# A change to a kernel

A Trainium2 kernel in raw Bass. Each change is traced through the code before it is run; then its result is given, and at the end why.

## The kernel

This version passes the check below. Parts that the changes do not touch are left out, as marked.

~~~python
from contextlib import ExitStack
import numpy as np
import concourse.bass as bass
from concourse import mybir
ALU = mybir.AluOpType
ACT = mybir.ActivationFunctionType
AX = mybir.AxisListType
F32 = mybir.dt.float32
BF16 = mybir.dt.bfloat16
I32 = mybir.dt.int32
I16 = mybir.dt.int16
U32 = mybir.dt.uint32
P = 128
EPS = 1e-5
# ... lines 15 to 18 left out
class Steps:
    def __init__(self, eng, sem):
        self.eng, self.sem, self.n, self.i, self.per, self.start = eng, sem, 0, None, 0, 0
    def enter(self, i, per):
        self.i, self.per, self.start = i, per, self.n
    def leave(self, times):
        assert self.n - self.start == self.per, (self.n - self.start, self.per)
        self.n = self.start + self.per * times
        self.i = None
    def put(self, ins):
        ins.then_inc(self.sem, 1)
        self.n += 1
        return self.n
    def need(self, n=None):
        n = self.n if n is None else n
        self.eng.wait_ge(self.sem, n if self.i is None else self.i * self.per + n)
# ... lines 35 to 41 stand in the diff
    DC = D // P
    E1 = NB
    E2 = W1.shape[1]
    H2 = W1.shape[3]
    HC2 = H2 // P
    NTILE = NT // P
    GR = wgT.shape[0]
    JS = P // NB
    JU = JS // 2
    PU = P // 2
    NCH = -(-((S + E1 * (JU - 1)) // JU) // 2)
    NCH = -(-NCH // 8) * 8
    NG = NCH // 4
    NIX = NCH + 8
    ROWW = D + E2 + 4
    C_LG, C_MR, C_ID = D, D + E2, D + E2 + 2
    R2 = NT + P
# ... lines 59 to 62 left out
    HD = D // NH
# ... lines 64 to 70 left out
    XB = NB + 1
    rows_d = nc.dram_tensor("rows_by_expert", (E2 * R2 + P, ROWW), F32).ap()
    x2_d = nc.dram_tensor("x_after_ffn", (NT, D), F32).ap()
    es = ExitStack()
    with es:
        def sb(name, shape, dt=F32, stack=es):
            return stack.enter_context(nc.sbuf_tensor(name, shape, dt))
        def sem(name):
# ... lines 79 to 85 stand in the diff
        before = sb("before", [P, P])
        iota_c = sb("iota_c", [P, P])
        iota_r = sb("iota_r", [P, 1])
        iota_ri = sb("iota_ri", [P, 1], I32)
        onesb = sb("onesb", [P, P], BF16)
        beforeb = sb("beforeb", [P, P], BF16)
        jslot = sb("jslot", [P, JS, NB])
        region = sb("region", [P, E2])
# ... lines 94 to 100 stand in the diff
        WoS = sb("WoS", [P, DC, D])
        bqS = sb("bqS", [P, DC])
# ... lines 103 to 112 left out
        ea = ExitStack()
        W1s = sb("W1s", [P, E2, DC, H2], F32, ea)
# ... lines 115 to 123 left out
        chkb = sb("chkb", [E1, P], F32, ea)
# ... lines 125 to 129 left out
        sp1 = sb("sp1", [P, 2], F32, ea)
        lmat = sb("lmat", [P, 2, P], F32, ea)
        rmat = sb("rmat", [P, 2, NIX], F32, ea)
        pm16i = sb("pm16i", [P, 1], I32, ea)
        pmS = sb("pmS", [P, 1], F32, ea)
        valid = sb("valid", [P, NIX], F32, ea)
        inv = sb("inv", [P, NIX], F32, ea)
        idxf = sb("idxf", [P, NIX], F32, ea)
        idxu = sb("idxu", [P, NIX], U32, ea)
        nid1 = sb("nid1", [P, NIX], F32, ea)
        ecmp = W2s[0:1, E2 - 2:E2].rearrange("p e c d -> p (e c d)")[:, 0:2 * NIX * E1].rearrange("p (n e) -> p n e", e=E1)
        ecf = sb("ecf", [1, 2 * NIX], F32, ea)
        eci = sb("eci", [1, 2 * NIX], I32, ea)
        wredT_s = sb("wredT_s", [GR, D], F32, ea)
# ... lines 144 to 158 stand in the diff
        amf = sb("amf", [P, 4], F32, ea)
        oh = sb("oh", [P, 4, E2], F32, ea)
        cnt = sb("cnt", [P, E2], F32, ea)
        pq = sb("pq", [P, 4, E2], F32, ea)
        pf = sb("pf", [P, 4], F32, ea)
        pi = sb("pi", [P, 2, 4], U32, ea)
        zi = sb("zi", [1, E2], I32, ea)
        nck = sb("nck", [P, 4, E2], F32, ea)
        ncki = sb("ncki", [P, E2], I32, ea)
        bcmp = sb("bcmp", [1, 2, NSX, E2], F32, ea)
        bt = sb("bt", [1, 4, NSX], F32, ea)
# ... lines 170 to 177 stand in the diff
        num = sb("num", [P, 4, E2], F32, ea)
# ... lines 179 to 203 left out
        cb = sb("cb", [P, DC, S], F32, eg)
# ... lines 205 to 236 left out
        ec.close()
# ... lines 238 to 254 stand in the diff
        s_cb, s_cxn, s_ct, s_cxt, s_ck, s_cke, s_cq, s_cqe, s_cv, s_cve = [
            sem(n) for n in ("s_cb", "s_cxn", "s_ct", "s_cxt", "s_ck", "s_cke", "s_cq", "s_cqe", "s_cv", "s_cve")]
        s_S, s_sub, s_exp, s_pT, s_pTe, s_pv, s_cn, s_cT, s_cTe, s_wo, s_fin = [
            sem(n) for n in ("s_S", "s_sub", "s_exp", "s_pT", "s_pTe", "s_pv", "s_cn", "s_cT", "s_cTe", "s_wo", "s_fin")]
        s_add = sem("s_add")
        s_cdone = sem("s_cdone")
        s_ctx, s_bnd, s_bndA, s_flag, s_vg, s_vn = [sem(n) for n in ("s_ctx", "s_bnd", "s_bndA", "s_flag", "s_vg", "s_vn")]
        n_cb, n_xn, n_ct, n_xt, n_kv, n_kb, n_q, n_qe = [sem(n) for n in ("n_cb", "n_xn", "n_ct", "n_xt", "n_kv", "n_kb", "n_q", "n_qe")]
        n_S, n_add, n_sub, n_exp, n_pT, n_pTe, n_pv = [sem(n) for n in ("n_S", "n_add", "n_sub", "n_exp", "n_pT", "n_pTe", "n_pv")]
        n_cn, n_cT, n_cTe, n_wo, n_fin = [sem(n) for n in ("n_cn", "n_cT", "n_cTe", "n_wo", "n_fin")]
# ... lines 265 to 268 left out
        s_h, s_ue, s_gs, s_hu = sem("s_h"), sem("s_ue"), sem("s_gs"), sem("s_hu")
        s_out = sem2("s_out")
        N_CONST = 12
        block = es.enter_context(nc.Block())
        @block.sync
        def _(sp):
            def load_expert(e):
                sp.dma_start(W1s[:, bass.ds(e, 1)], W1[:, bass.ds(e, 1)]).then_inc(s_w, 16)
                sp.dma_start(W2s[:, bass.ds(e, 1)], W2[:, bass.ds(e, 1)]).then_inc(s_w, 16)
            sp.dma_start(itoki[:], itok).then_inc(s_itok, 16)
# ... lines 279 to 289 stand in the diff
            sp.dma_start(WkS[:], WkT).then_inc(s_cw, 16)
# ... lines 291 to 293 left out
            sp.dma_start(bkS[:], bk).then_inc(s_cw, 16)
# ... lines 295 to 316 stand in the diff
                    r = sp.value_load(b_row[0:1, bass.ds(g * 4 + u, 1)], min_val=0, max_val=E2 * R2)
                    sp.dma_start(row[h][:, u, :], rows_d[bass.ds(r, P), :]).then_inc(s_ld[h], 16)
# ... lines 319 to 336 left out
            with sp.Fori(0, NTILE // 4) as i:
                for k in range(2):
                    sp.wait_ge(s_y, i * 4 + (2 * k + 2))
                    sp.dma_start(out[bass.ds(i * 4 * P + 2 * k * P, 2 * P), :].rearrange("(t p) d -> p t d", p=P),
                                 yo[:, k]).then_inc(s_out[k], 16)
            for k in range(2):
                sp.wait_ge(s_out[k], 16 * (NTILE // 4) + 16)
# ... lines 344 to 407 stand in the diff
                        pool.wait_ge(s_x2, i * 8 + (h * 4 + u + 1))
                        pool.sem_inc(s_idle, 1)
                        pool.indirect_dma_start(x2_d, bass.IndirectOffsetOnAxis(ap=niU[:, h, u:u + 1], axis=0),
                                                row[h][:, u, 0:D], None, bounds_check=NT - 1,
                                                oob_is_err=False).then_inc(s_sc2[h], 16)
            pool.wait_ge(s_bnd, 1)
            pool.partition_all_reduce(boundA[:], bound[:], P, bass.bass_isa.ReduceOp.max).then_inc(s_bndA, 1)
# ... lines 415 to 421 left out
            with pool.If(narrow == 1):
# ... lines 423 to 425 left out
                def context(bt, h):
                    pool.tensor_copy(nCB[h][:], ctxs[:, bass.ds(bt, 1), :, S - KW:S].rearrange("p o c s -> p (o c) s")
                                     .unsqueeze(2).broadcast_to([P, DC, 2, KW])).then_inc(n_cb, 1)
# ... lines 429 to 433 left out
                pool.wait_ge(n_kv, NB + 2)
            with pool.Else():
# ... lines 436 to 442 stand in the diff
            pool.drain().then_inc(s_cdone, 1)
# ... lines 444 to 456 left out
        @block.scalar
# ... lines 458 to 489 stand in the diff
                act.dma_start(rows_d[bass.ds(r, P), :], zeros[:]).then_inc(s_zd, 16)
            act.activation(tscr[:], tscr[:], ACT.Gelu)
            def scores_rows(g, h):
                act.wait_ge(s_dl, g + 1)
                act.activation(th[:], dl[:], ACT.Tanh, scale=0.5).then_inc(s_th, 1)
                for p in range(2):
                    act.wait_ge(s_tb, g * 2 + (p + 1))
                    act.copy(xt[h][:, 2 * p:2 * p + 2].rearrange("p u c t -> p (u c t)"), bank[p][:]).then_inc(s_xtb, 1)
# ... lines 498 to 618 left out
            with act.Fori(0, NTILE // 4) as i:
                def hidden_out(u):
                    act.wait_ge(s_hT, i * 4 + (u + 1))
                    act.copy(hqT[:, u % 2].rearrange("p c t -> p (c t)"), bank[6][:].bitcast(BF16)).then_inc(s_hTe, 1)
# ... lines 623 to 626 left out
                for u in range(4):
# ... lines 628 to 684 stand in the diff
                    for v in range(u + 1):
                        pe.matmul(bank[7][:, u * E2:(u + 1) * E2], (beforeb if v == u else onesb)[:], ohb[:, v, :],
                                  start=v == 0, stop=v == u)
# ... lines 688 to 706 stand in the diff
                pe.wait_ge(s_xb, g * 4 + 4)
                for p in range(2):
# ... lines 709 to 715 stand in the diff
                for h in range(2):
# ... lines 717 to 719 left out
                    def up(u):
                        ex = expert(u)
# ... lines 722 to 734 left out
                    def down(u):
                        ex = expert(u)
# ... lines 737 to 990 left out
        def _(v):
            st = Steps(v, s_v)
            tt, ts, red = v.tensor_tensor, v.tensor_scalar, v.tensor_reduce
            def bc(ap, n):
# ... lines 995 to 1021 stand in the diff
            st.link(tt(posq[:], posq[:], ohs[:], ALU.mult))
            st.link(red(pos1[:], posq[:], AX.X, ALU.add))
# ... lines 1024 to 1027 left out
            for c in range(2):
                ts(lmat[:, c, :], jslot[:].rearrange("p j b -> p (j b)"), pos1f[:, 2 + c:3 + c], sp1[:, c:c + 1],
# ... lines 1030 to 1070 stand in the diff
                st.link(ins)
                v.sem_inc(s_idle, 1)
                for u in range(4):
                    ins = v.max_index(i8[:, u, :], m8[:, u, :], R[:, u, C_LG:C_LG + E2])
# ... lines 1075 to 1127 stand in the diff
            st.link(ts(ncki[:], ncki[:], P.bit_length() - 1, None, ALU.logical_shift_right))
# ... lines 1129 to 1142 left out
            st.link(ts(b_exp[:], bt[:, 0], float(E2 - 1), None, ALU.min))
            ts(b_row[:], bt[:, 3], float(E2 * R2), None, ALU.min).then_inc(s_btab, 1)
            v.wait_ge(s_btab, 1)
# ... lines 1146 to 1152 stand in the diff
            red(bound[:, 5:6], maskS[:], AX.XY, ALU.max, apply_absolute_value=True)
            red(mrow[:, 0, :], maskS[:, :, 0:S - KW], AX.X, ALU.max)
            st.link(red(mrow[:, 1, :], maskS[:, :, S - KW:S], AX.X, ALU.max))
            st.link(tt(mrow[:, 2, :], mrow[:, 0, :], mrow[:, 1, :], ALU.subtract))
            red(bound[:, 6:7], mrow[:, 2, :], AX.X, ALU.max).then_inc(s_bnd, 1)
            v.wait_ge(s_w, 16 * (2 * E2 + 2))
            def prepare(g, h, idx):
                R = row[h]
                v.wait_ge(s_ld[h], idx * 64 + 64)
# ... lines 1162 to 1168 stand in the diff
                v.tensor_copy(niU[:, h, :], niF[:, 1, :])
# ... lines 1170 to 1176 left out
                v.sem_inc(s_idle, 1)
            prepare(0, 0, 0)
            with v.Fori(0, NG2 // 2) as i:
                st.enter(i, 2 * 8)
                for h in range(2):
# ... lines 1182 to 1184 left out
                    def hidden(u):
                        ex = expert(u)
# ... lines 1187 to 1447 left out
            def group(g, last_results):
                rows_norm(g + 1)
                v.wait_ge(s_h, g * 4 + 4)
                scales([rows4, pair(0), pair(1)])
                rows_values()
                if last_results:
                    results(g - 1)
                values(*((hq[p][:], pair(p)[0], wraw[:, p, :], 2, NB2, 4 * NBX + 2 * NB2 * p, s_hu, s_hq) for p in range(2)))
# ... lines 1456 to 1467 left out
def kernel(x, itok_S_0_31, ctx_1024, mask_1x1xSxS2_fk1, L0_ffn_w_red, L0_ffn_wg, L0_ffn_W1, L0_ffn_b1, L0_ffn_W2,
# ... lines 1469 to 1473 left out
    A = np.asarray
    B, S, D = x.shape
    NH, HD = 16, D // 16
# ... lines 1477 to 1483 left out
    bv[:, 0:HD] = A(L1_xattn_bv).reshape(NH, HD)
    FF = L1_ffn_gate_w.shape[0]
    arrays = {
# ... lines 1487 to 1492 stand in the diff
        "W1": c(A(L0_ffn_W1).reshape(8, D // P, P, -1).transpose(2, 0, 1, 3)),
        "b1": c(A(L0_ffn_b1)),
        "W2": c(A(L0_ffn_W2).reshape(8, -1, P, D).transpose(2, 0, 1, 3)),
# ... lines 1496 to 1517 left out
~~~

## The check

Each version is built for the chip and then run in the instruction-level simulator with its race detector on. The run must end, and the outputs must be finite and agree with the reference within bounds. A version can fail by a data race, a semaphore race, a deadlock, NaN or inf, wrong values, a read of memory that it has not written, or a refusal by the build. The simulator fills memory that was never written with NaN and refuses most reads of bytes that still belong to an earlier tile.

## Change 1, to the kernel above

~~~diff
--- before.py
+++ after.py
@@ -35,7 +35,7 @@
     def link(self, ins):
         self.put(ins)
         self.need()
-def two_layers_kernel(nc, x, itok, ctxT, mask, w_redT, wgT, W1, b1, W2, b2,
+def two_layers_kernel(nc, x, itok, ctxT, ctxO, mask, w_redT, wgT, W1, b1, W2, b2,
                       WqT, bq, WkT, bk, WvT, bv, WoT, bo, gate_w, up_w, down_w, s_in, s_in_down, out):
     NT, D = x.shape
     NB, S = ctxT.shape[1], ctxT.shape[3]
@@ -79,7 +79,10 @@
             return es.enter_context(nc.semaphore(name))
         def sem2(name):
             return [sem(f"{name}{h}") for h in range(2)]
-        bank = [es.enter_context(nc.psum_tensor(f"bank{i}", [P, 512], F32)) for i in range(8)]
+        bank = [es.enter_context(nc.psum_tensor(f"bank{i}", [P, 512], F32)) for i in range(2)]
+        quad = es.enter_context(nc.psum_tensor("quad", [P, 4, 512], F32))
+        bank += [quad[:, i] for i in range(4)]
+        bank += [es.enter_context(nc.psum_tensor(f"bank{i}", [P, 512], F32)) for i in range(6, 8)]
         ident = sb("ident", [P, P])
         identb = sb("identb", [P, P], BF16)
         ones = sb("ones", [P, P])
@@ -94,7 +97,8 @@
         zeros = sb("zeros", [P, ROWW])
         epsc = sb("epsc", [P, 1])
         tscr = sb("tscr", [P, 1])
-        ctxs = sb("ctxs", [P, XB, DC, S])
+        CW = S + 2 * E2
+        ctxs = sb("ctxs", [P, XB, DC, CW])
         WqS = sb("WqS", [P, DC, D])
         WkS = sb("WkS", [P, DC, D])
         WvS = sb("WvS", [P, DC, NH * VW])
@@ -144,15 +148,18 @@
         wgT_s = sb("wgT_s", [GR, E2], F32, ea)
         wg2 = sb("wg2", [GR, E2], F32, ea)
         rnorm = sb("rnorm", [P, 2, E2], F32, ea)
-        gw = sb("gw", [P, DC, E2], F32, ea)
-        ic = sb("ic", [P, 2, 4], U32, ea)
-        xg = [sb(f"xg{h}", [P, 4, D], F32, ea) for h in range(2)]
-        row = [sb(f"row{h}", [P, 4, ROWW], F32, ea) for h in range(2)]
-        xn = [sb(f"xn{k}", [P, 4, D], F32, ea) for k in range(2)]
-        xt = [sb(f"xt{k}", [P, 4, DC, P], F32, ea) for k in range(2)]
+        wmean = sb("wmean", [GR, 2], F32, ea)
+        gwp = sb("gwp", [P, DC, 32], F32, ea)
+        xg = [sb(f"xg{h}", [P, 4, D], F32, ea) for h in range(3)]
+        row = [sb(f"row{h}", [P, 4, ROWW], F32, ea) for h in range(3)]
+        xn0 = sb("xn0", [P, 4, D], F32, ea)
+        xts = sb("xts", [P, 2, 4, DC, P], F32, ea)
+        xt = [xts[:, k] for k in range(2)]
         bst = sb("bst", [P, 2, 4, 6], F32, ea)
-        mv = sb("mv", [P, 4, 2], F32, ea)
-        rs = sb("rs", [P, 4], F32, ea)
+        mv = sb("mv", [P, 2, 4, 2], F32, ea)
+        rs = sb("rs", [P, 2, 4], F32, ea)
+        nmr = sb("nmr", [P, 2, 4], F32, ea)
+        lgt = sb("lgt", [P, 4, 2 * E2], F32, ea)
         ohb = sb("ohb", [P, 4, E2], BF16, ea)
         m8 = sb("m8", [P, 4, 8], F32, ea)
         i8 = sb("i8", [P, 4, 8], U32, ea)
@@ -170,8 +177,11 @@
         b_row = sb("b_row", [1, NSX], I32, ea)
         b_exp = sb("b_exp", [1, NSX], I32, ea)
         hid = sb("hid", [P, 4, H2], F32, ea)
-        xz = hid[:].rearrange("p u h -> p (u h)").rearrange("p (u z c t) -> p u z c t", u=4, z=2, c=DC)
+        xz = [hid[:].rearrange("p u h -> p (u h)").rearrange("p (u z c t) -> p u z c t", u=4, z=2, c=DC),
+              xts[:].rearrange("p k u c t -> p (k u c t)").rearrange("p (u z c t) -> p u z c t", u=4, z=2, c=DC)]
+        ctxN = W1s[:].rearrange("p e c h -> p (e c h)").rearrange("p (e c d) -> p e c d", e=NB, c=DC)
         hidT = sb("hidT", [P, 2, HC2, P], F32, ea)
+        gexT = hidT[:].rearrange("p k c t -> p k (c t)")
         lmx = sb("lmx", [P, 4], F32, ea)
         dl = sb("dl", [P, 4, E2], F32, ea)
         th = sb("th", [P, 4, E2], F32, ea)
@@ -238,17 +248,20 @@
         s_const, s_itok, s_w, s_gatew, s_zero0 = sem("s_const"), sem("s_itok"), sem("s_w"), sem("s_gatew"), sem("s_zero0")
         s_v, s_p = sem("s_v"), sem("s_p")
         s_pe0, s_dv0, s_sq0 = sem("s_pe0"), sem("s_dv0"), sem("s_sq0")
-        s_tab, s_ic = sem("s_tab"), sem("s_ic")
-        s_gath, s_scat = sem2("s_gath"), sem2("s_scat")
-        s_st, s_sd, s_xn, s_t, s_xt = sem2("s_st"), sem2("s_sd"), sem2("s_xn"), sem2("s_t"), sem2("s_xt")
-        s_mm, s_x1, s_lg, s_oh, s_rk, s_pos = sem("s_mm"), sem("s_x1"), sem("s_lg"), sem("s_oh"), sem("s_rk"), sem("s_pos")
+        s_tab, s_ctn = sem("s_tab"), sem2("s_ctn")
+        s_gath, s_scat = [[sem(f"{n}{k}") for k in range(3)] for n in ("s_gath", "s_scat")]
+        s_st, s_sd = sem2("s_st"), sem2("s_sd")
+        s_nmr, s_xn, s_t, s_xt = sem("s_nmr"), sem("s_xn"), sem("s_t"), sem("s_xt")
+        s_cen, s_gw, s_gwc, s_ge1, s_get, s_ge2, s_gex, s_eci = [
+            sem(n) for n in ("s_cen", "s_gw", "s_gwc", "s_ge1", "s_get", "s_ge2", "s_gex", "s_eci")]
+        s_mm, s_x1, s_oh, s_rk, s_pos = sem("s_mm"), sem("s_x1"), sem("s_oh"), sem("s_rk"), sem("s_pos")
         s_ziv, s_zd, s_btab = sem("s_ziv"), sem("s_zd"), sem("s_btab")
         s_ld, s_sc2 = sem2("s_ld"), sem2("s_sc2")
         s_dl, s_th, s_xb, s_tb, s_xtb = sem("s_dl"), sem("s_th"), sem("s_xb"), sem("s_tb"), sem("s_xtb")
         s_h1, s_hb, s_ge, s_ht, s_hte, s_o, s_ot, s_x2 = (sem("s_h1"), sem("s_hb"), sem("s_ge"), sem("s_ht"), sem("s_hte"),
                                                           sem("s_o"), sem("s_ot"), sem("s_x2"))
         s_bdone = sem("s_bdone")
-        s_free, s_idle = sem("s_free"), sem("s_idle")
+        s_idle = sem("s_idle")
         s_cw, s_kbz = sem("s_cw"), sem("s_kbz")
         s_cx = [sem(f"s_cx{k}") for k in range(NTILE // 4)]
         s_cst, s_csd = sem("s_cst"), sem("s_csd")
@@ -279,11 +292,13 @@
             sp.dma_start(wredT_s[:], w_redT).then_inc(s_gatew, 16)
             sp.dma_start(wgT_s[:], wgT).then_inc(s_gatew, 16)
             for b0 in range(0, NB, 4):
-                sp.dma_start(ctxs[:, b0:b0 + 4], ctxT[:, b0:b0 + 4]).then_inc(s_ctx, 16)
+                sp.dma_start(ctxN[:, b0:b0 + 4], ctxO[:, b0:b0 + 4]).then_inc(s_ctn[b0 // 8], 16)
+            for b0 in range(0, NB, 4):
+                sp.dma_start(ctxs[:, b0:b0 + 4, :, 0:S], ctxT[:, b0:b0 + 4]).then_inc(s_ctx, 16)
             sp.wait_ge(s_const, N_CONST)
             sp.dma_start(rows_d[E2 * R2:E2 * R2 + P, :], zeros[:]).then_inc(s_zero0, 16)
-            for h in range(2):
-                sp.wait_ge(s_gath[h], 64)
+            for k in range(3):
+                sp.wait_ge(s_gath[k], 64)
             sp.dma_start(b1s[:], b1.rearrange("e h -> (e h)").partition_broadcast(P).rearrange("p (e h) -> p e h", e=E2)).then_inc(s_w, 16)
             sp.dma_start(b2s[:], b2.rearrange("e h -> (e h)").partition_broadcast(P).rearrange("p (e h) -> p e h", e=E2)).then_inc(s_w, 16)
             sp.dma_start(WqS[:], WqT).then_inc(s_cw, 16)
@@ -295,22 +310,18 @@
             sp.dma_start(bvS[:], bv.partition_broadcast(P)).then_inc(s_cw, 16)
             sp.dma_start(boS[:], bo.partition_broadcast(P)).then_inc(s_cw, 16)
             sp.dma_start(maskS[:], mask).then_inc(s_cw, 16)
-            for e in range(E2 - NG // 2):
+            sp.wait_ge(s_ge1, 2)
+            for e in range(E2):
+                sp.wait_ge(s_x1, 2 * e + 2)
                 load_expert(e)
-            sp.sem_inc(s_free, 2)
-            with sp.Fori(0, NG // 2) as i:
-                for h in range(2):
-                    sp.wait_ge(s_scat[h], i * 64 + 64)
-                    sp.sem_inc(s_free, 1)
-                load_expert(i + (E2 - NG // 2))
             sp.wait_ge(s_ziv, 1)
             for e in range(0, E2, 2):
                 r = sp.value_load(zi[0:1, e:e + 1], min_val=0, max_val=E2 * R2)
                 sp.dma_start(rows_d[bass.ds(r, P), :], zeros[:]).then_inc(s_zd, 16)
             sp.wait_ge(s_zero0, 16)
             sp.wait_ge(s_btab, 1)
-            for h in range(2):
-                sp.wait_ge(s_scat[h], 64 * (NG // 2))
+            for k in range(3):
+                sp.wait_ge(s_scat[k], 64 * len(range(k, NG, 3)))
             sp.wait_ge(s_zd, 16 * E2)
             def load_group(g, h):
                 for u in range(4):
@@ -344,64 +355,60 @@
         @block.gpsimd
         def _(pool):
             st = Steps(pool, s_p)
-            pool.memset(ident[:], 0.0)
-            pool.memset(ones[:], 1.0)
-            pool.memset(zeros[:], 0.0).then_inc(s_const, 1)
-            st.link(pool.memset(epsc[:], EPS))
+            pool.iota(iota_c[:], pattern=[[1, P]], base=0, channel_multiplier=0,
+                      allow_small_or_imprecise_dtypes=True).then_inc(s_const, 1)
+            st.link(pool.memset(ones[:], 1.0))
+            pool.affine_select(out=before[:], in_=ones[:], compare_op=ALU.is_gt, fill=0.0, base=0,
+                               pattern=[[1, P]], channel_multiplier=-1).then_inc(s_const, 1)
+            pool.iota(jslot[:], pattern=[[1, JS], [0, NB]], base=0, channel_multiplier=0,
+                      allow_small_or_imprecise_dtypes=True).then_inc(s_const, 1)
+            pool.iota(sp1[:], pattern=[[P, 2]], base=1, channel_multiplier=1,
+                      allow_small_or_imprecise_dtypes=True).then_inc(s_const, 1)
+            pool.iota(iota_ri[:], pattern=[[0, 1]], base=0, channel_multiplier=1).then_inc(s_const, 1)
+            st.link(pool.memset(ident[:], 0.0))
             pool.affine_select(out=ident[:], in_=ident[:], compare_op=ALU.not_equal, fill=1.0, base=0,
                                pattern=[[-1, P]], channel_multiplier=1).then_inc(s_const, 1)
-            pool.affine_select(out=before[:], in_=ones[:], compare_op=ALU.is_gt, fill=0.0, base=0,
-                               pattern=[[1, P]], channel_multiplier=-1).then_inc(s_const, 1)
-            pool.iota(iota_c[:], pattern=[[1, P]], base=0, channel_multiplier=0,
-                      allow_small_or_imprecise_dtypes=True).then_inc(s_const, 1)
+            pool.memset(epsc[:], EPS)
+            pool.memset(tscr[:], 1.0)
+            pool.memset(gwp[:], 0.0).then_inc(s_const, 1)
+            pool.memset(zeros[:], 0.0).then_inc(s_const, 1)
             pool.iota(iota_r[:], pattern=[[0, 1]], base=0, channel_multiplier=1,
-                      allow_small_or_imprecise_dtypes=True).then_inc(s_const, 1)
-            pool.iota(iota_ri[:], pattern=[[0, 1]], base=0, channel_multiplier=1).then_inc(s_const, 1)
-            pool.iota(jslot[:], pattern=[[1, JS], [0, NB]], base=0, channel_multiplier=0,
                       allow_small_or_imprecise_dtypes=True).then_inc(s_const, 1)
             pool.iota(region[:], pattern=[[R2, E2]], base=0, channel_multiplier=0,
                       allow_small_or_imprecise_dtypes=True).then_inc(s_const, 1)
-            pool.memset(tscr[:], 1.0).then_inc(s_const, 1)
-            pool.wait_ge(s_const, 9)
+            pool.wait_ge(s_const, 10)
             pool.tensor_copy(identb[:], ident[:])
             pool.tensor_copy(onesb[:], ones[:])
             pool.tensor_copy(beforeb[:], before[:]).then_inc(s_const, 1)
-            pool.iota(sp1[:], pattern=[[P, 2]], base=1, channel_multiplier=1,
-                      allow_small_or_imprecise_dtypes=True).then_inc(s_const, 1)
             st.link(pool.affine_select(out=ownh[:], in_=ones[:, 0:HG], compare_op=ALU.is_ge, fill=0.0, base=0,
                                        pattern=[[-HD, HG]], channel_multiplier=1))
             st.link(pool.affine_select(out=ownh[:], in_=ownh[:], compare_op=ALU.is_ge, fill=0.0, base=HD - 1,
                                        pattern=[[HD, HG]], channel_multiplier=-1))
+            pool.memset(hid[:], 0.0)
+            pool.memset(xts[:], 0.0)
             pool.memset(ctxs[:, NB:XB], 0.0).then_inc(s_const, 1)
-            def gather(g, h):
-                pool.tensor_copy(ic[:, h, :], idxu[:, bass.ds(g * 4, 4)]).then_inc(s_ic, 1)
-                pool.wait_ge(s_ic, g + 1)
+            def gather(g):
                 pool.sem_inc(s_idle, 1)
                 for u in range(4):
-                    pool.indirect_dma_start(xg[h][:, u, :], None, x,
-                                            bass.IndirectOffsetOnAxis(ap=ic[:, h, u:u + 1], axis=0)).then_inc(s_gath[h], 16)
-            pool.wait_ge(s_tab, 1)
-            for h in range(2):
-                gather(h, h)
-            def scatter(g, h):
+                    pool.indirect_dma_start(xg[g % 3][:, u, :], None, x,
+                                            bass.IndirectOffsetOnAxis(ap=idxu[:, 4 * g + u:4 * g + u + 1], axis=0)).then_inc(s_gath[g % 3], 16)
+            def scatter(g):
                 pool.wait_ge(s_pos, g + 1)
                 pool.sem_inc(s_idle, 1)
                 for u in range(4):
-                    pool.indirect_dma_start(rows_d, bass.IndirectOffsetOnAxis(ap=pi[:, h, u:u + 1], axis=0),
-                                            row[h][:, u, :], None, bounds_check=E2 * R2 - 1,
-                                            oob_is_err=False).then_inc(s_scat[h], 16)
-            def gather_ahead(g, h):
-                pool.wait_ge(s_x1, g * 2 + 2)
-                gather(g + 2, h)
-            gather_ahead(0, 0)
-            with pool.Fori(0, NG // 2 - 1) as i:
-                for h in range(2):
-                    gather_ahead(i * 2 + (h + 1), 1 - h)
-                    scatter(i * 2 + h, h)
-            scatter(NG - 2, 0)
-            scatter(NG - 1, 1)
-            pool.wait_ge(s_gath[0], 64 * (NG // 2) + 64)
-            pool.wait_ge(s_gath[1], 64 * (NG // 2))
+                    pool.indirect_dma_start(rows_d, bass.IndirectOffsetOnAxis(ap=pi[:, g % 2, u:u + 1], axis=0),
+                                            row[g % 3][:, u, :], None, bounds_check=E2 * R2 - 1,
+                                            oob_is_err=False).then_inc(s_scat[g % 3], 16)
+            pool.wait_ge(s_tab, 1)
+            for g in range(3):
+                gather(g)
+            for g in range(NG):
+                if g:
+                    scatter(g - 1)
+                if g + 3 < NG:
+                    pool.wait_ge(s_x1, 2 * g + 2)
+                    gather(g + 3)
+            scatter(NG - 1)
             with pool.Fori(0, NG2 // 2) as i:
                 for h in range(2):
                     for u in range(4):
@@ -436,7 +443,7 @@
                 pool.sem_inc(s_cv, 1)
                 with pool.Fori(0, NB) as b:
                     pool.wait_ge(s_cv, b + 1)
-                    pool.tensor_copy(cb[:], ctxs[:, bass.ds(b, 1), :, :].rearrange("p o c s -> p (o c) s")).then_inc(s_cb, 1)
+                    pool.tensor_copy(cb[:], ctxs[:, bass.ds(b, 1), :, 0:S].rearrange("p o c s -> p (o c) s")).then_inc(s_cb, 1)
                 pool.wait_ge(s_cv, NB + 1)
             pool.wait_ge(s_wmx, 1)
             pool.partition_all_reduce(gmx[:, 3:6], gmx[:, 0:3], P, bass.bass_isa.ReduceOp.max).then_inc(s_war, 1)
@@ -458,32 +465,45 @@
         def _(act):
             act.wait_ge(s_const, N_CONST)
             act.activation(tscr[:], epsc[:], ACT.Sqrt)
-            act.wait_ge(s_pe0, 1)
+            act.wait_ge(s_pe0, 2)
             act.activation(rnorm[:, 0, :], bank[7][:, 0:E2], ACT.Sqrt).then_inc(s_sq0, 1)
-            def evacuate(g, k):
+            act.wait_ge(s_gw, 1)
+            for c in range(DC):
+                ins = act.copy(ctxs[:, 0:NB, c, S:S + E2], gwp[:, c, 0:E2].unsqueeze(1).broadcast_to([P, NB, E2]))
+            ins.then_inc(s_gwc, 1)
+            for b in range(2):
+                act.wait_ge(s_ge1, b + 1)
+                act.copy(gexT[:, b, :], bank[4 + b]).then_inc(s_get, 1)
+            def evacuate(g):
                 for p in range(2):
-                    act.wait_ge(s_t[k], g * 2 + (p + 1))
-                    if k == 0:
-                        for z in range(2):
-                            ins = act.copy(xz[:, 2 * p:2 * p + 2, z, :, z * PU:(z + 1) * PU],
-                                           bank[p][:].rearrange("p (u c t) -> p u c t", u=2, c=DC)[..., z * PU:(z + 1) * PU])
-                        ins.then_inc(s_xt[0], 1)
-                        continue
-                    act.copy(xt[k][:, 2 * p:2 * p + 2].rearrange("p u c t -> p (u c t)"), bank[4 * k + p][:]).then_inc(s_xt[k], 1)
-            def deviations(g, k, h):
+                    act.wait_ge(s_t, g * 2 + (p + 1))
+                    for z in range(2):
+                        ins = act.copy(xz[g % 2][:, 2 * p:2 * p + 2, z, :, z * PU:(z + 1) * PU],
+                                       bank[p][:].rearrange("p (u c t) -> p u c t", u=2, c=DC)[..., z * PU:(z + 1) * PU])
+                    ins.then_inc(s_xt, 1)
+            def deviations(g, k):
                 act.wait_ge(s_st[k], g + 1)
-                var = row[h][:, :, C_MR + 1] if k else mv[:, :, 1]
+                var = row[g % 3][:, :, C_MR + 1] if k else mv[:, g % 2, :, 1]
                 act.activation(var, var, ACT.Sqrt, bias=epsc[:, 0:1]).then_inc(s_sd[k], 1)
-            act.wait_ge(s_tab, 1)
-            deviations(0, 0, 0)
-            evacuate(0, 0)
-            with act.Fori(0, NG // 2) as i:
-                for h in range(2):
-                    g = i * 2 + h
-                    deviations(g + 1, 0, 1 - h)
-                    evacuate(g + 1, 0)
-                    deviations(g, 1, h)
-                    evacuate(g, 1)
+            def normalised(g):
+                act.wait_ge(s_nmr, g + 1)
+                for u in range(4):
+                    ins = act.activation(xn0[:, u, :], xg[g % 3][:, u, :], ACT.Identity, bias=nmr[:, g % 2, u:u + 1],
+                                         scale=rs[:, g % 2, u:u + 1])
+                    if u % 2:
+                        ins.then_inc(s_xn, 1)
+            deviations(0, 0)
+            normalised(0)
+            deviations(1, 0)
+            evacuate(0)
+            normalised(1)
+            for g in range(NG):
+                if g + 1 < NG:
+                    evacuate(g + 1)
+                deviations(g, 1)
+                if g + 2 < NG:
+                    deviations(g + 2, 0)
+                    normalised(g + 2)
             act.wait_ge(s_ziv, 1)
             for e in range(1, E2, 2):
                 r = act.value_load(zi[0:1, e:e + 1], min_val=0, max_val=E2 * R2)
@@ -628,57 +648,66 @@
                     hidden_out(u)
         @block.tensor
         def _(pe):
-            pe.wait_ge(s_const, N_CONST)
+            pe.wait_ge(s_const, 2)
             pe.wait_ge(s_dv0, 1)
-            pe.matmul(bank[7][:, 0:E2], ones[0:GR, :], wg2[:], start=True, stop=True).then_inc(s_pe0, 1)
-            pe.wait_ge(s_dv0, 2)
             pe.matmul(bank[0][:, 0:E1], before[:], ohs[:, 0, :], start=True, stop=True)
             pe.matmul(bank[0][:, E1:2 * E1], before[:], ohs[:, 1, :], start=True, stop=False)
             pe.matmul(bank[0][:, E1:2 * E1], ones[:], ohs[:, 0, :], start=False, stop=True)
             for c in range(2):
                 ins = pe.matmul(bank[1][0:E1, 0:1], ohs[:, c, :], ones[:, 0:1], start=c == 0, stop=c == 1)
             ins.then_inc(s_pe0, 1)
+            pe.wait_ge(s_cen, 1)
+            pe.matmul(bank[7][:, 0:E2], ones[0:GR, :], wg2[:], start=True, stop=True).then_inc(s_pe0, 1)
+            pe.wait_ge(s_dv0, 2)
+            pe.matmul(bank[2][:, 0:E1], chkb[:], before[0:E1, 0:E1], start=True, stop=True)
+            pe.matmul(bank[2][:, E1:2 * E1], chkb[:], before[0:E1, 0:E1], start=True, stop=False)
+            pe.wait_ge(s_const, 6)
+            pe.matmul(bank[2][:, E1:2 * E1], chkb[:], ident[0:E1, 0:E1], start=False, stop=True).then_inc(s_pe0, 1)
             for c in range(DC):
                 ins = pe.matmul(bank[6][:, c * E2:(c + 1) * E2], wredT_s[:, c * P:(c + 1) * P], wgT_s[:], start=True, stop=True)
             ins.then_inc(s_pe0, 1)
             pe.wait_ge(s_dv0, 3)
-            pe.matmul(bank[2][:, 0:E1], chkb[:], before[0:E1, 0:E1], start=True, stop=True)
-            pe.matmul(bank[2][:, E1:2 * E1], chkb[:], before[0:E1, 0:E1], start=True, stop=False)
-            pe.matmul(bank[2][:, E1:2 * E1], chkb[:], ident[0:E1, 0:E1], start=False, stop=True).then_inc(s_pe0, 1)
-            pe.wait_ge(s_dv0, 4)
             for c in range(2):
                 ins = pe.matmul(bank[3][:, 0:NIX], lmat[:, c, :], rmat[:, c, :], start=c == 0, stop=c == 1)
             ins.then_inc(s_pe0, 1)
-            pe.wait_ge(s_tab, 1)
+            pe.wait_ge(s_gw, 1)
+            for b in range(2):
+                pe.wait_ge(s_ctn[b], 32)
+                for c in range(DC):
+                    for j in range(4):
+                        e = 8 * b + 2 * j
+                        ins = pe.matmul(bank[4 + b][32 * j:32 * j + 32, :], gwp[:, c, :], ctxN[:, e:e + 2, c, :],
+                                        start=c == 0, stop=c == DC - 1)
+                ins.then_inc(s_ge1, 1)
+            for b in range(2):
+                pe.wait_ge(s_get, b + 1)
+                for n in range(4):
+                    ins = pe.transpose(bank[6 + b][:, n * P:(n + 1) * P], gexT[:, b, n * P:(n + 1) * P], ident[:])
+                ins.then_inc(s_ge2, 1)
+            pe.wait_ge(s_const, N_CONST)
+            pe.wait_ge(s_eci, 1)
             pe.wait_ge(s_ctx, 16 * (NB // 4))
-            def turn(g, k):
+            pe.wait_ge(s_gwc, 1)
+            pe.wait_ge(s_gex, 1)
+            def turn(g):
                 for p in range(2):
-                    pe.wait_ge(s_xn[k], g * 4 + (2 * p + 2))
+                    pe.wait_ge(s_xn, g * 2 + (p + 1))
                     for u in range(2):
                         for c in range(DC):
-                            ins = pe.transpose(bank[4 * k + p][:, (u * DC + c) * P:(u * DC + c + 1) * P],
-                                               xn[k][:, 2 * p + u, c * P:(c + 1) * P], ident[:])
-                    ins.then_inc(s_t[k], 1)
-            def products(g):
-                for u in range(4):
-                    if u % 2 == 0:
-                        pe.wait_ge(s_xt[0], g * 2 + (u // 2 + 1))
-                    o = (u % 2) * D
+                            ins = pe.transpose(bank[p][:, (u * DC + c) * P:(u * DC + c + 1) * P],
+                                               xn0[:, 2 * p + u, c * P:(c + 1) * P], ident[:])
+                    ins.then_inc(s_t, 1)
+            def products(g, p):
+                if g:
+                    pe.wait_ge(s_x1, (g - 1) * 2 + (p + 1))
+                for u in (2 * p, 2 * p + 1):
                     for z in range(2):
-                        ex = pe.value_load(eci[0:1, bass.ds((g * 4 + u) * 2 + z, 1)], min_val=0, max_val=E1 - 1)
+                        ex = pe.value_load(eci[0:1, (g * 4 + u) * 2 + z:(g * 4 + u) * 2 + z + 1], min_val=0, max_val=E1 - 1)
                         for c in range(DC):
-                            ins = pe.matmul(bank[2 + u // 2][:, o:o + D], xz[:, u, z, c, :],
+                            ins = pe.matmul(quad[:, u, 0:CW], xz[g % 2][:, u, z, c, :],
                                             ctxs[:, bass.ds(ex, 1), c, :].rearrange("p o s -> p (o s)"),
                                             start=z + c == 0, stop=z + c == DC)
-                    if u % 2:
-                        ins.then_inc(s_mm, 1)
-            def logits(g):
-                pe.wait_ge(s_xt[1], g * 2 + 2)
-                for u in range(4):
-                    for c in range(DC):
-                        ins = pe.matmul(bank[6][:, u * E2:(u + 1) * E2], xt[1][:, u, c, :], gw[:, c, :],
-                                        start=c == 0, stop=c == DC - 1)
-                ins.then_inc(s_lg, 1)
+                ins.then_inc(s_mm, 1)
             def ranks(g):
                 pe.wait_ge(s_oh, g + 1)
                 for u in range(4):
@@ -688,19 +717,15 @@
                 for v in range(4):
                     ins = pe.matmul(bank[7][:, 4 * E2:5 * E2], onesb[:], ohb[:, v, :], start=v == 0, stop=v == 3)
                 ins.then_inc(s_rk, 1)
-            def group(g, ranks_before=True):
-                products(g)
-                if ranks_before:
+            turn(0)
+            for g in range(NG):
+                pe.wait_ge(s_xt, g * 2 + 2)
+                products(g, 0)
+                if g + 1 < NG:
+                    turn(g + 1)
+                if g:
                     ranks(g - 1)
-                turn(g + 1, 0)
-                turn(g, 1)
-                logits(g)
-            turn(0, 0)
-            group(0, False)
-            with pe.Fori(0, NG // 2 - 1) as i:
-                for h in range(2):
-                    group(i * 2 + (h + 1))
-            group(NG - 1)
+                products(g, 1)
             ranks(NG - 1)
             pe.wait_ge(s_w, 16 * (2 * E2 + 2))
             def rows_in(g, h):
@@ -709,7 +734,7 @@
                     for u in range(2):
                         for c in range(DC):
                             ins = pe.transpose(bank[p][:, (u * DC + c) * P:(u * DC + c + 1) * P],
-                                               xn[0][:, 2 * p + u, c * P:(c + 1) * P], ident[:])
+                                               xn0[:, 2 * p + u, c * P:(c + 1) * P], ident[:])
                     ins.then_inc(s_tb, 1)
             rows_in(0, 0)
             with pe.Fori(0, NG2 // 2) as i:
@@ -995,27 +1020,31 @@
                 return ap.unsqueeze(2).broadcast_to([ap.shape[0], ap.shape[1], n])
             def bm(ap, n):
                 return ap.unsqueeze(1).broadcast_to([ap.shape[0], n, ap.shape[1]])
-            v.wait_ge(s_const, N_CONST)
-            st.link(v.memset(hid[:], 0.0))
-            v.wait_ge(s_gatew, 32)
-            tt(wg2[:], wgT_s[:], wgT_s[:], ALU.mult).then_inc(s_dv0, 1)
             v.wait_ge(s_itok, 16)
             st.link(v.tensor_copy(itf[:], itoki[:]))
             st.link(ts(neg[:], itf[:], 0.0, float(E1), ALU.is_lt, ALU.mult))
             st.link(tt(itf[:], itf[:], neg[:], ALU.add))
             st.link(ts(itf[:], itf[:], 0.0, float(E1 - 1), ALU.max, ALU.min))
+            v.wait_ge(s_const, 1)
+            st.need()
             tt(ohs[:], bm(iota_c[:, 0:E1], 2), bc(itf[:], E1), ALU.is_equal).then_inc(s_dv0, 1)
-            v.wait_ge(s_pe0, 2)
+            v.wait_ge(s_gatew, 32)
+            tt(wg2[:], wgT_s[:], wgT_s[:], ALU.mult)
+            st.link(red(wmean[:, 0:1], wredT_s[:], AX.X, ALU.add))
+            st.link(ts(wmean[:, 1:2], wmean[:, 0:1], 1.0 / D, None, ALU.mult))
+            ts(wredT_s[:], wredT_s[:], wmean[:, 1:2], None, ALU.subtract).then_inc(s_cen, 1)
+            v.wait_ge(s_pe0, 1)
             st.link(ts(chki[:], bank[1][0:E1, 0:1], float(JU - 1), None, ALU.add))
             st.link(ts(chki[:], chki[:], JU.bit_length() - 1, None, ALU.logical_shift_right))
             st.link(v.tensor_copy(chkf[:], chki[:]))
+            v.wait_ge(s_const, 2)
+            st.need()
             ts(chkb[:], ones[0:E1, :], chkf[:, 0:1], None, ALU.mult).then_inc(s_dv0, 1)
-            v.wait_ge(s_sq0, 1)
-            st.link(ts(rnorm[:, 0, :], rnorm[:, 0, :], 1e-4, None, ALU.max))
-            st.link(v.reciprocal(rnorm[:, 1, :], rnorm[:, 0, :]))
+            v.wait_ge(s_const, 5)
+            st.link(ts(pm16i[:], iota_ri[:], NB - 1, None, ALU.bitwise_and))
+            st.link(v.tensor_copy(pmS[:], pm16i[:]))
+            st.link(ts(pmS[:], pmS[:], float(S), -1.0, ALU.mult, ALU.add))
             v.wait_ge(s_pe0, 3)
-            st.link(tt(gw[:], bank[6][:, 0:DC * E2].rearrange("p (c e) -> p c e", c=DC), bm(rnorm[:, 1, :], DC), ALU.mult))
-            v.wait_ge(s_pe0, 4)
             st.link(v.tensor_copy(cse[:].rearrange("p c e -> p (c e)"), bank[2][:, 0:2 * E1]))
             st.link(v.scalar_tensor_tensor(posq[:], bm(cse[:, 0, :], 2), float(JU),
                                            bank[0][:, 0:2 * E1].rearrange("p (c e) -> p c e", c=2), ALU.mult, ALU.add))
@@ -1030,41 +1059,71 @@
                    ALU.is_equal, ALU.mult)
                 ins = ts(rmat[:, c, :], iota_c[:, 0:NIX], pos1f[:, c:c + 1], None, ALU.is_equal)
             ins.then_inc(s_dv0, 1)
-            st.link(ts(pm16i[:], iota_ri[:], NB - 1, None, ALU.bitwise_and))
-            st.link(v.tensor_copy(pmS[:], pm16i[:]))
-            st.link(ts(pmS[:], pmS[:], float(S), None, ALU.mult))
+            v.wait_ge(s_sq0, 1)
+            st.link(ts(rnorm[:, 0, :], rnorm[:, 0, :], 1e-4, None, ALU.max))
+            st.link(v.reciprocal(rnorm[:, 1, :], rnorm[:, 0, :]))
+            v.wait_ge(s_pe0, 4)
+            v.wait_ge(s_const, 7)
+            st.need()
+            tt(gwp[:, :, 0:E2], bank[6][:, 0:DC * E2].rearrange("p (c e) -> p c e", c=DC), bm(rnorm[:, 1, :], DC),
+               ALU.mult).then_inc(s_gw, 1)
+            v.wait_ge(s_pe0, 5)
+            st.link(ts(idxf[:], bank[3][:, 0:NIX], 1.0, pmS[:, 0:1], ALU.max, ALU.add))
+            v.tensor_copy(idxu[:], idxf[:]).then_inc(s_tab, 1)
             st.link(tt(ecmp, bc(iota_c[0:1, 0:2 * NIX], E1), bm(cse[0:1, 1, :], 2 * NIX), ALU.is_ge))
             st.link(red(ecf[:], ecmp, AX.X, ALU.add))
-            st.link(ts(eci[:], ecf[:], float(E1 - 1), None, ALU.min))
-            v.wait_ge(s_pe0, 5)
+            ts(eci[:], ecf[:], float(E1 - 1), None, ALU.min).then_inc(s_eci, 1)
             st.link(ts(valid[:], bank[3][:, 0:NIX], 0.0, None, ALU.is_gt))
             st.link(ts(inv[:], valid[:], -FAR, FAR, ALU.mult, ALU.add))
-            st.link(ts(idxf[:], bank[3][:, 0:NIX], -1.0, 0.0, ALU.add, ALU.max))
-            st.link(ts(idxf[:], idxf[:], pmS[:, 0:1], None, ALU.add))
-            st.link(ts(nid1[:], idxf[:], 1.0, None, ALU.add))
-            st.link(v.tensor_copy(cnt[:], region[:]))
-            for h in range(2):
-                st.link(v.memset(row[h][:, :, C_ID:ROWW], 0.0))
-            v.tensor_copy(idxu[:], idxf[:]).then_inc(s_tab, 1)
-            def stats1(g, h, idx):
-                v.wait_ge(s_gath[h], idx * 64 + 64)
-                for u in range(4):
-                    ins = v.bn_stats(bst[:, 0, u, :], xg[h][:, u, :])
+            ts(nid1[:], idxf[:], 1.0, None, ALU.add)
+            v.wait_ge(s_const, 10)
+            v.tensor_copy(cnt[:], region[:])
+            for k in range(3):
+                st.link(v.memset(row[k][:, :, C_ID:ROWW], 0.0))
+            for b in range(2):
+                v.wait_ge(s_ge2, b + 1)
+                for q in range(2):
+                    ins = v.tensor_copy(ctxs[:, 8 * b + q:8 * b + q + 7:2, :, S + E2:CW],
+                                        bank[6 + b][:, 2 * q * P:(2 * q + 2) * P]
+                                        .rearrange("p (c j e) -> p j c e", c=DC, e=32)[..., 0:E2])
+            ins.then_inc(s_gex, 1)
+            def stats1(g):
+                v.wait_ge(s_gath[g % 3], 64 * (g // 3) + 64)
+                for u in range(4):
+                    ins = v.bn_stats(bst[:, 0, u, :], xg[g % 3][:, u, :])
                 st.link(ins)
                 v.sem_inc(s_idle, 1)
                 for u in range(4):
-                    ins = v.bn_aggr(mv[:, u, :], bst[:, 0, u, :])
+                    ins = v.bn_aggr(mv[:, g % 2, u, :], bst[:, 0, u, :])
                 ins.then_inc(s_st[0], 1)
-            def norm1(g, h):
+            def inverses(g):
                 v.wait_ge(s_sd[0], g + 1)
-                st.link(v.reciprocal(rs[:], mv[:, :, 1]))
-                for u in range(4):
-                    ts(xn[0][:, u, :], xg[h][:, u, :], mv[:, u, 0:1], rs[:, u:u + 1], ALU.subtract, ALU.mult).then_inc(s_xn[0], 1)
-            stats1(0, 0, 0)
-            norm1(0, 0)
-            def choice(g, R):
-                v.wait_ge(s_lg, g + 1)
-                st.link(v.tensor_copy(R[:, :, C_LG:C_LG + E2], bank[6][:, 0:4 * E2].rearrange("p (u e) -> p u e", u=4)))
+                st.link(v.reciprocal(rs[:, g % 2, :], mv[:, g % 2, :, 1]))
+                v.scalar_tensor_tensor(nmr[:, g % 2, :], mv[:, g % 2, :, 0], -1.0, rs[:, g % 2, :],
+                                       ALU.mult, ALU.mult).then_inc(s_nmr, 1)
+            def sums(g, p):
+                R = row[g % 3]
+                v.wait_ge(s_mm, g * 2 + (p + 1))
+                tt(R[:, 2 * p:2 * p + 2, 0:D], xg[g % 3][:, 2 * p:2 * p + 2, :], quad[:, 2 * p:2 * p + 2, 0:D], ALU.add)
+                v.tensor_copy(lgt[:, 2 * p:2 * p + 2, :], quad[:, 2 * p:2 * p + 2, S:CW]).then_inc(s_x1, 1)
+            def row_stats(g):
+                R = row[g % 3]
+                v.wait_ge(s_x1, g * 2 + 2)
+                for u in range(4):
+                    ins = v.bn_stats(bst[:, 1, u, :], R[:, u, 0:D])
+                st.link(ins)
+                v.sem_inc(s_idle, 1)
+                for u in range(4):
+                    ins = v.bn_aggr(R[:, u, C_MR:C_MR + 2], bst[:, 1, u, :])
+                ins.then_inc(s_st[1], 1)
+                v.tensor_copy(R[:, :, C_ID], nid1[:, 4 * g:4 * g + 4])
+                st.link(tt(lgt[:, :, 0:E2], lgt[:, :, 0:E2], bc(mv[:, g % 2, :, 1], E2), ALU.mult))
+                st.link(tt(lgt[:, :, 0:E2], lgt[:, :, 0:E2], lgt[:, :, E2:2 * E2], ALU.add))
+            def choice(g):
+                R = row[g % 3]
+                v.wait_ge(s_sd[1], g + 1)
+                st.link(v.reciprocal(R[:, :, C_MR + 1], R[:, :, C_MR + 1]))
+                st.link(tt(R[:, :, C_LG:C_LG + E2], lgt[:, :, 0:E2], bc(R[:, :, C_MR + 1], E2), ALU.mult))
                 v.sem_inc(s_idle, 1)
                 for u in range(4):
                     ins = v.max(m8[:, u, :], R[:, u, C_LG:C_LG + E2])
@@ -1075,53 +1134,33 @@
                 st.link(ins)
                 st.link(v.tensor_copy(amf[:], i8[:, :, 0]))
                 st.link(tt(oh[:], bm(iota_c[:, 0:E2], 4), bc(amf[:], E2), ALU.is_equal))
-                tt(ohb[:], oh[:], bc(valid[:, bass.ds(g * 4, 4)], E2), ALU.mult).then_inc(s_oh, 1)
-            def places(g, h):
+                tt(ohb[:], oh[:], bc(valid[:, 4 * g:4 * g + 4], E2), ALU.mult).then_inc(s_oh, 1)
+            def places(g):
                 v.wait_ge(s_rk, g + 1)
                 st.link(tt(pq[:], bank[7][:, 0:4 * E2].rearrange("p (u e) -> p u e", u=4), bm(cnt[:], 4), ALU.add))
                 st.put(tt(cnt[:], cnt[:], bank[7][:, 4 * E2:5 * E2], ALU.add))
                 st.link(tt(pq[:], pq[:], ohb[:], ALU.mult))
                 st.link(red(pf[:], pq[:], AX.X, ALU.add))
-                st.link(tt(pf[:], pf[:], inv[:, bass.ds(g * 4, 4)], ALU.add))
-                v.tensor_copy(pi[:, h, :], pf[:]).then_inc(s_pos, 1)
-            def group(g, h, gathers, before=True):
-                R = row[h]
-                if before:
-                    choice(g - 1, row[1 - h])
-                else:
-                    v.wait_ge(s_t[0], 2)
-                stats1(g + 1, 1 - h, gathers)
-                norm1(g + 1, 1 - h)
-                v.wait_ge(s_free, g + 1)
-                for p in range(2):
-                    v.wait_ge(s_mm, g * 2 + (p + 1))
-                    tt(R[:, 2 * p:2 * p + 2, 0:D], xg[h][:, 2 * p:2 * p + 2, :],
-                       bank[2 + p][:].rearrange("p (u d) -> p u d", u=2), ALU.add).then_inc(s_x1, 1)
-                v.wait_ge(s_x1, g * 2 + 2)
-                for u in range(4):
-                    ins = v.bn_stats(bst[:, 1, u, :], R[:, u, 0:D])
-                st.link(ins)
-                v.sem_inc(s_idle, 1)
-                for u in range(4):
-                    ins = v.bn_aggr(R[:, u, C_MR:C_MR + 2], bst[:, 1, u, :])
-                ins.then_inc(s_st[1], 1)
-                v.tensor_copy(R[:, :, C_ID], nid1[:, bass.ds(g * 4, 4)])
-                v.wait_ge(s_sd[1], g + 1)
-                st.link(v.reciprocal(R[:, :, C_MR + 1], R[:, :, C_MR + 1]))
-                for u in range(4):
-                    ts(xn[1][:, u, :], R[:, u, 0:D], R[:, u, C_MR:C_MR + 1], R[:, u, C_MR + 1:C_MR + 2],
-                       ALU.subtract, ALU.mult).then_inc(s_xn[1], 1)
-                if before:
-                    places(g - 1, 1 - h)
-            group(0, 0, 0, False)
-            with v.Fori(0, NG // 2 - 1) as i:
-                st.enter(i, 2 * 14)
-                for h in range(2):
-                    group(i * 2 + (h + 1), 1 - h, i + 1)
-                st.leave(NG // 2 - 1)
-            group(NG - 1, 1, NG // 2)
-            choice(NG - 1, row[1])
-            places(NG - 1, 1)
+                st.link(tt(pf[:], pf[:], inv[:, 4 * g:4 * g + 4], ALU.add))
+                v.tensor_copy(pi[:, g % 2, :], pf[:]).then_inc(s_pos, 1)
+            for g in range(2):
+                stats1(g)
+                inverses(g)
+            for g in range(NG):
+                if g >= 3:
+                    v.wait_ge(s_scat[g % 3], 64 * (g // 3))
+                sums(g, 0)
+                if g:
+                    places(g - 1)
+                sums(g, 1)
+                row_stats(g)
+                if g + 2 < NG:
+                    stats1(g + 2)
+                choice(g)
+                if g + 2 < NG:
+                    inverses(g + 2)
+            places(NG - 1)
+            v.wait_ge(s_pos, NG)
             v.tensor_copy(zi[:], cnt[0:1, :]).then_inc(s_ziv, 1)
             st.link(tt(nck[:, 0, :], cnt[:], region[:], ALU.subtract))
             st.link(ts(ncki[:], nck[:, 0, :], float(P - 1), None, ALU.add))
@@ -1146,7 +1185,7 @@
             v.wait_ge(s_cw, 16 * 9)
             st.link(ts(maskS[:], maskS[:], -1.0e9, None, ALU.mult))
             st.link(v.memset(bound[:], 0.0))
-            for n, a in enumerate((WqS[:], WkS[:], ctxs[:, 0:NB].rearrange("p b c s -> p (b c) s"))):
+            for n, a in enumerate((WqS[:], WkS[:], ctxs[:, 0:NB, :, 0:S].rearrange("p b c s -> p (b c) s"))):
                 red(bound[:, n:n + 1], a, AX.XY, ALU.max, apply_absolute_value=True)
             for n, a in enumerate((bqS[:], bkS[:])):
                 red(bound[:, 3 + n:4 + n], a, AX.X, ALU.max, apply_absolute_value=True)
@@ -1162,7 +1201,7 @@
                 st.link(red(lmx[:], R[:, :, C_LG:C_LG + E2], AX.X, ALU.max))
                 tt(dl[:], R[:, :, C_LG:C_LG + E2], bc(lmx[:], E2), ALU.subtract).then_inc(s_dl, 1)
                 for u in range(4):
-                    ts(xn[0][:, u, :], R[:, u, 0:D], R[:, u, C_MR:C_MR + 1], R[:, u, C_MR + 1:C_MR + 2],
+                    ts(xn0[:, u, :], R[:, u, 0:D], R[:, u, C_MR:C_MR + 1], R[:, u, C_MR + 1:C_MR + 2],
                        ALU.subtract, ALU.mult).then_inc(s_xb, 1)
                 st.link(ts(niF[:, 1, :], R[:, :, C_ID], 0.0, FAR, ALU.is_equal, ALU.mult))
                 st.link(v.scalar_tensor_tensor(niF[:, 1, :], R[:, :, C_ID], -1.0, niF[:, 1, :], ALU.add, ALU.add))
@@ -1487,6 +1526,7 @@
         "x": c(A(x).reshape(B * S, D)),
         "itok": c(A(itok_S_0_31).reshape(S // P, P).T),
         "ctxT": c(A(ctx_1024).transpose(2, 0, 1).reshape(D // P, P, B, S).transpose(1, 2, 0, 3)),
+        "ctxO": c(A(ctx_1024).reshape(B, S // P, P, D).transpose(2, 0, 1, 3)),
         "mask": c(A(mask_1x1xSxS2_fk1).reshape(S // P, P, S).transpose(1, 0, 2)),
         "w_redT": c(A(L0_ffn_w_red).T),
         "wgT": c(A(L0_ffn_wg).T),
~~~

### Trace

1. Hunks in order.
   - Signature: gains `ctxO`.
   - PSUM: banks 2 to 5 become `quad`.
   - `ctxs`: widens from S to CW = S + 2*E2.
   - Buffers: three `xg` and three `row`, one `xn0`, `xts` viewed as `xt` and `xz[1]`, doubled `mv`/`rs`/`nmr`, new `lgt`, `gwp`, `wmean`; `ctxN` aliases W1s, `gexT` aliases hidT.
   - Semaphores: `s_gath` and `s_scat` become three each; new `s_cen`, `s_gw`, `s_gwc`, `s_ge1`, `s_get`, `s_ge2`, `s_gex`, `s_eci`, `s_nmr`, `s_ctn`; `s_free`, `s_ic`, `s_lg` go.
   - SP: ctxN loads, expert loads paced by `s_x1`.
   - Pool: constants reordered, gather/scatter unrolled.
   - ACT: does the normalising and the evacuation. PE: reordered prologue, `products` carries the logits.
   - DVE: new prologue, `sums`, `row_stats`, `choice`, `places`. Host: `ctxO` array.

2. Shapes. `xz` fixes 4*H2 = 4*2*DC*128. With S = D = 256, DC is 2 and H2 is 512. NB = 16 and E2 = 8 give CW = 272. JS = 8 and JU = 4, so NCH = ceil(ceil((256+48)/4)/2) = 38, rounded to 40. NG is 10 and NIX is 48. `ctxN` needs 16*2*256 = 8192 elements, and W1s has 8*2*512 = 8192. `xts` has 2048, as `xz[1]` needs. All fit.

3. `s_const`: iota_c 1, before 2, jslot 3, sp1 4, iota_ri 5, ident 6, gwp 7, zeros 8, iota_r 9, region 10, beforeb 11, ctxs 12. The early waits 1, 2, 5, 6, 7, 10 each follow their producer, and N_CONST = 12 is met.

4. Prologue handshakes. `s_dv0`: ohs 1, chkb 2, rmat 3. `s_pe0`: bank 1 gives 1, bank 7 gives 2, bank 2 gives 3, bank 6 gives 4, bank 3 gives 5. DVE waits 1, 3, 4, 5 and ACT waits 2. Is there a cycle? PE's second increment needs only `s_cen`, which follows the gate loads; DVE's `s_sq0` needs ACT, which needs Pool's constants and `s_pe0` 2. No cycle appears.

5. Is the logit algebra right? `wredT_s` is centred over D, so gw is centred and x1's mean drops out. Columns S:S+E2 give xn0·gw, multiplied by std from `mv[..., 1]`; columns S+E2:CW give the context product. Their sum times 1/std of the row is the logit. For the second block, `gexT` row 32j+e and column (q, c, t) is transposed into `bank[6+b]`, and the destination `8*b+q : 8*b+q+7 : 2` picks experts 8b+q+2j. For b=1, q=1 that is 9, 11, 13, 15. Values agree.

6. PSUM. The four 32-partition outputs of `bank[4 + b]` lie in separate quadrants, and the Trainium skill's page on PSUM calls groups in different quadrants of one bank independent, so c outer and j inner is sound. Bank 3 is still read for `valid` after `s_eci`, yet PE also waits `s_gex`, which DVE raises later. Bank 7 returns to PE only after `s_get` (ACT's sqrt came before it) and later `s_gex`. In the loop, `products(g, p)` waits `s_x1` at (g-1)*2+p+1, raised by the `lgt` copy that reads the same banks last. Closed.

7. W1s against ctxN: SP waits `s_ge1` 2 before `load_expert(0)`. PE had waited 32 on both `s_ctn`, two transfers each. `ecmp` in W2s experts 6 and 7 is overwritten only after `s_x1` 14. Closed.

8. Group loop, `xn0` and `xz`. g=0: PE turn(0), products(0,0), turn(1) needs `s_xn` 4, from ACT's normalised(1), run before its loop. `normalised(g+2)` follows `evacuate(g+1)`, so xn0's transposes have finished. `evacuate(g+1)` waits on turn(g+1), which follows products(g-1,1) on PE, so xz[(g+1)%2] is free. `inverses(g+2)` rewrites rs[g%2] after `s_sd[0]` at g+3, which ACT raises behind normalised(g). Progress holds: choice(g) needs deviations(g,1), which needs only evacuate(g+1).

9. `xg` and `row`. gather(g+3) into xg[g%3] waits `s_x1` 2g+2. Before sums(g,0) DVE waits `s_scat[g % 3]` at 64*(g//3): g=3 waits scatter(0), g=9 waits 192 on slot 0, which covers scatters 0, 3, 6. The row buffers are protected.

10. `pi` has only two halves. Which wait guards them? Writer: `v.tensor_copy(pi[:, g % 2, :], pf[:])` in places(g). Reader: `IndirectOffsetOnAxis(ap=pi[:, g % 2, u:u + 1], axis=0)` in scatter(g). So places(g) must follow scatter(g-2).
    - places(2) runs in DVE trip 3, after the wait for scatter(0), which read pi[:, 0]. Ordered.
    - places(5) runs in trip 6, after `s_scat[0]` at 128, scatter(3), which read pi[:, 1]. Ordered.
    - places(8) runs in trip 9, after scatter(6). Ordered.
    - places(9) runs after the loop by `places(NG - 1)`, with no trip 10 and no `s_scat` wait. It writes pi[:, 1]; scatter(7) read pi[:, 1] and counts on `s_scat[1]`, whose last DVE wait was in trip 7, at 128, for scatter(4).

11. Does anything else carry scatter(7) back to DVE? Pool issues it at its trip 8 after `s_pos` 8. Its gathers end with g+3 = 9, issued at trip 6, before scatter(7). places(9) waits `s_rk` 10, which comes from PE through `s_oh` 10, DVE's own choice(9). ACT and PE wait on no scatter. SP waits on all scatters, but SP's later signals are not awaited before places(9). Even if Pool reads the offsets at issue rather than in the transfer, no edge leads from Pool past scatter(7) to DVE. The removed `s_free` chain did supply it: group(9) needed `s_free` 10, two initial plus eight, hence scatter(7). The write to pi[:, 1] is unordered with scatter(7)'s read.

12. Space: the growth is about 7 KiB per partition (one more row buffer 4288 bytes, ctxs 2176 bytes, small tiles), and many allocations are left out, so the total cannot be formed. Unseen uses of `ctxs` in the left-out lines cannot be judged.

13. The arithmetic, the PSUM handover and the counters all close. The finding is the missing order between scatter(7) and places(9) over pi[:, 1], a gap in the wait graph on every schedule. The race detector is expected to report it; a refusal for space is the remaining rival.

Verdict before the run: it fails with a data race (chance of passing: 10 in 100).

### Result

The version failed with a data race.

~~~text
RaceCondition: Single-core race (core 0)
WRITE(pi) without proper synchronization with prior op READ(pi) that updates s_scat1 to 144, but this WRITE only waited on s_scat1 >= 128.
Prior Instruction I-834 :  PL DMACopy out=[dt.float32@rows_by_expert_set:[[268, 33920], [1, 268]]] in=[dt.float32@row1_set:[[1072, 128], [1, 268]], dt.uint32@pi_set+4:[[8, 128], [1, 1]], R[Pool_val_33791_832]] queue=qPoolDynamic mode=Copy oob_is_err=False cce_op=AluOpType.bypass single_packet=False ant_dge_precooked=False  update:S[s_scat1]+=16
Current Instruction I-6114 : DVE TensorCopy wait:S[s_v]>=190 out=[dt.uint32@pi_set+4:[[8, 128], [1, 4]]] in=[dt.float32@pf_set:[[4, 128], [1, 4]]]  update:S[s_pos]++1
~~~

## Trying a fix

Steps 10 and 11 found this fault. The WRITE is places(9)'s copy into `pi[:, 1]` (pi_set+4). The READ is scatter(7)'s first transfer, lifting s_scat1 from 128 to 144. The s_scat1 >= 128 wait was trip 7's, covering scatters 1 and 4.

~~~diff
--- before.py
+++ after.py
@@ -1160,4 +1160,5 @@
                 if g + 2 < NG:
                     inverses(g + 2)
+            v.wait_ge(s_scat[NG % 3], 64 * (NG // 3))
             places(NG - 1)
             v.wait_ge(s_pos, NG)
~~~

With NG = 10 the new wait is s_scat[1] at 192, exactly scatters 1, 4 and 7 at 64 each, so the last write of pi[:, 1] follows scatter(7). Scatter(7) needs only s_pos 8, raised by places(7) in trip 8, so no deadlock arises. No space is added. What remains is a fault hidden behind the first: values, or ordering in the later phases and left-out uses of ctxs. Chance of passing: 82 in 100.

The patched version passed the check.

The run confirms the added wait; the patched version was not run on a chip. The patch cures the fault with no edge beyond the one needed. It gives up any overlap of `places(9)` with `scatter(7)`; the wait could also stand right before the `pi` copy. The forecast's "needs only s_pos 8" is incomplete: in Pool's order `s_tab` 1 and `s_x1` 14 come first, both met earlier.

## Why change 1 failed

The rule that decides comes from the message, and the code shows that no edge exists. By the Trainium skill's pages on the overview and on DMA, engines meet only through semaphores, and a DMA has landed only at its full increment. Before the change `v.wait_ge(s_free, g + 1)` protected these lines. A late scatter on a chip could use group 9's offsets and misplace rows (not run).

The trace in hindsight. The forecast was right, for the real cause. Steps 10 and 11 decided it, and their counts hold.

Step 4, "needs only `s_cen`": PE first passes `s_const` 2 and `s_dv0` 1 too; both come earlier, so no cycle follows.

Step 8, "needs only evacuate(g+1)": `deviations(g,1)` also waits `s_st[1]` at g+1, raised by `row_stats(g)` ahead of `choice(g)`. Progress still holds.

Step 2 writes the inner division of `NCH` as a ceiling; the code floors it, but 304/4 is exactly 76, so 38 and 40 stand. Step 2's D and S rest on left-out shapes; the message's row of 268 bears out D + E2 + 4. The failing version was built, which settles step 12's space doubt and step 13's rival forecast of a refusal. The patched version passed, so the unseen uses of `ctxs` that step 12 could not judge brought no fault that the check reports.

To carry over. When a wait is removed or replaced, check every buffer that it protected, companion buffers that rotate over a different count included, and check the calls peeled off after the loop as well, where no later trip's wait covers them.
